# A change to a kernel

A Trainium2 kernel in Tile for eight cores. Each change is traced through the code before it is run; then its result is given, and at the end why.

## The inputs

From the reference program:

~~~python
kernel_name = 'mk_decoder_postln_d1_seqx_r4_52bafe'
~~~

The reference program's inputs, by name, type and shape, before any split over the cores:

~~~text
x: bfloat16 [2, 1024, 256]
ctx_1024: bfloat16 [2, 64, 256]
L0_attn_W_in: bfloat16 [256, 64]
L0_attn_b_in: bfloat16 [64]
L0_attn_W_gate: bfloat16 [256, 256]
L0_attn_b_gate: bfloat16 [256]
L0_attn_W_out: bfloat16 [256, 256]
L0_attn_b_out: bfloat16 [256]
L0_attn_A: bfloat16 [64, 64]
L0_attn_Bm: bfloat16 [64, 64]
L0_attn_C: bfloat16 [256, 64]
L0_attn_D: bfloat16 [256, 64]
L0_xattn_Wq: bfloat16 [256, 256]
L0_xattn_bq: bfloat16 [256]
L0_xattn_Wk: bfloat16 [256, 256]
L0_xattn_bk: bfloat16 [256]
L0_xattn_Wv: bfloat16 [256, 256]
L0_xattn_bv: bfloat16 [256]
L0_xattn_Wo: bfloat16 [256, 256]
L0_xattn_bo: bfloat16 [256]
L0_ffn_Wr: bfloat16 [256, 8]
L0_ffn_br: bfloat16 [8]
L0_ffn_W_up: bfloat16 [4, 256, 682]
L0_ffn_b_up: bfloat16 [4, 682]
L0_ffn_W_down: bfloat16 [8, 682, 256]
L0_ffn_b_down: bfloat16 [8, 256]
~~~

## The kernel

This version passes the check below.

~~~python
import numpy as np
import ml_dtypes
import concourse.bass as bass
from concourse import mybir
from concourse.replica_groups import get_cc_xor_peer_info
A = mybir.AluOpType
ACTF = mybir.ActivationFunctionType
AX = mybir.AxisListType
ET = mybir.EngineType
dt = mybir.dt
F32 = dt.float32
BF = dt.bfloat16
GROUPS = [list(range(8))]
EPS = 1e-5
F = 682
CAP = 256.0
ROUNDS = 6
def input_shard_spec():
    return {
        "x": ("core_a", ("core_b", "hbm"), None),
        "ctx_1024": ("core_a", None, None),
    }
def _tables():
    ident = np.eye(128, dtype=np.float32)
    ones = np.ones((128, 128), np.float32)
    mask = np.zeros((128, 8), np.float32)
    for p in range(128):
        mask[p, p // 16] = 0.25
    selc = np.zeros((128, 16), np.float32)
    for p in range(128):
        selc[p, p % 16] = 1.0
    small = np.concatenate([ident, ones, mask, selc], 1)
    sel = np.zeros((16, 1024), np.float32)
    for b in range(8):
        for m in range(128):
            sel[2 * b + m // 64, b * 128 + m] = -1.0
    pm = np.zeros((8, 64, 24), np.float32)
    for c in range(8):
        for d in range(3):
            j = c - 1 - d
            if j >= 0 and j // 4 == c // 4:
                pm[c, :, d * 8 + j] = 1.0
    f = np.zeros((ROUNDS, 16))
    df = np.zeros((ROUNDS, 16))
    i = np.arange(16)
    f[0] = 2.0 ** (-64 + 4 * (i + 1))
    f[1] = 2.0 ** (4 * (i + 1) / 17.0)
    w = 2.0 ** (4 / 17.0) - 1
    for r in range(2, ROUNDS):
        f[r] = 1 + w * (i + 1) / 17.0
        w = w / 17.0 * (1 + 2.0 ** -16)
    for r in range(ROUNDS):
        df[r] = f[r] - np.concatenate([[2.0 ** -64 if r == 0 else 1.0], f[r][:-1]])
    add = np.concatenate([np.tile((f[2:] - 1).T, (8, 1)), np.tile(df[2:].reshape(1, -1), (128, 1))], 1)
    tf = np.concatenate([np.tile(f.T, (8, 1)), np.tile(df.reshape(1, -1), (128, 1)), add], 1)
    bf = ml_dtypes.bfloat16
    return small.astype(bf), sel.astype(bf), pm.astype(bf), tf.astype(np.float32)
def kernel(tc, ins, outs):
    nc = tc.nc
    out = outs[0]
    small_np, sel_np, pm_np, f32_np = _tables()
    small_d = nc.inline_tensor(small_np, name="tab_small")
    sel_d = nc.inline_tensor(sel_np, name="tab_sel")
    pm_d = nc.inline_tensor(pm_np, name="tab_pm")
    f32_d = nc.inline_tensor(f32_np, name="tab_f32")
    V, S, G, T = nc.vector, nc.scalar, nc.gpsimd, nc.tensor
    NTF = f32_np.shape[1]
    with tc.sbuf_pool(name="sbuf", bufs=1) as sb, tc.psum_pool(name="ps", bufs=7) as pp, tc.psum_pool(name="pd", bufs=1) as pd:
        def t_(shape, dtype, name):
            return sb.tile(shape, dtype, name=name)
        def ps(shape, dtype=F32):
            return pp.tile(shape, dtype, name="bank", tag="bank")
        def mm(o, lhsT, rhs, start, stop):
            T.matmul(o, lhsT=lhsT, rhs=rhs, start=start, stop=stop, skip_group_check=True)
        def flat(ap):
            return ap.rearrange("p a b -> p (a b)")
        x_sb = t_([128, 2, 256], BF, "x_sb")
        tab = t_([128, 280], BF, "tab")
        win = t_([128, 2, 64], BF, "win")
        ch1 = t_([64, 128], BF, "ch1")
        bm = t_([128, 64], BF, "bm")
        cd = t_([128, 2, 128], BF, "cd")
        wg = t_([128, 2, 256], BF, "wg")
        wo1 = t_([128, 2, 256], BF, "wo1")
        ctx = t_([64, 256], BF, "ctx")
        wq = t_([128, 2, 256], BF, "wq")
        wk = t_([128, 2, 256], BF, "wk")
        wv = t_([128, 2, 256], BF, "wv")
        wo2 = t_([128, 2, 256], BF, "wo2")
        wr = t_([128, 2, 8], BF, "wr")
        wup = t_([128, 4, 2, F], BF, "wup")
        wdn = t_([128, 4, 5, 2, 256], BF, "wdn")
        wdl = t_([128, 8, 256], BF, "wdl")
        wupl = t_([128, 2, 2, 128], BF, "wupl")
        brow = t_([26, 128], BF, "brow")
        bul = t_([2, 128], BF, "bul")
        brw = t_([128, 5, 256], BF, "brw")
        pm = t_([64, 3, 8], BF, "pm")
        zz = t_([128, 512], BF, "zz")
        V.memset(zz[:], 0.0)
        V.memset(brw[:, 3], 0.0)
        sel = t_([128, 1024], BF, "sel")
        G.memset(sel[:], 0.0)
        tf = t_([128, NTF], F32, "tf")
        def kt(a):
            return a[:, :].rearrange("(k p) f -> p k f", p=128)
        def row(a):
            return a[:].unsqueeze(0)
        ld = nc.sync.dma_start
        ld(out=ch1[:, 0:64], in_=ins["L0_attn_A"][:, :])
        ld(out=tab[:], in_=small_d[:, :])
        ld(out=x_sb[:], in_=ins["x"][0].rearrange("(t p) h -> p t h", p=128))
        ld(out=bm[64:128, :], in_=ins["L0_attn_Bm"][:, :])
        ld(out=win[:], in_=kt(ins["L0_attn_W_in"]))
        ld(out=brw[0:1, 3, 0:64], in_=row(ins["L0_attn_b_in"]))
        ld(out=cd[:, :, 0:64], in_=kt(ins["L0_attn_C"]))
        ld(out=cd[:, :, 64:128], in_=kt(ins["L0_attn_D"]))
        ld(out=wg[:], in_=kt(ins["L0_attn_W_gate"]))
        pid = nc.sync.partition_id()
        ld(out=pm[:], in_=pm_d[bass.ds(pid, 1), :, :].rearrange("o p f -> (o p) f"))
        ld(out=ctx[:], in_=ins["ctx_1024"][0])
        ld(out=wk[:], in_=kt(ins["L0_xattn_Wk"]))
        ld(out=wv[:], in_=kt(ins["L0_xattn_Wv"]))
        ld(out=wo1[:], in_=kt(ins["L0_attn_W_out"]))
        V.memset(bul[:], 0.0)
        V.memset(brw[:, 0:3], 0.0)
        V.memset(brw[:, 4], 0.0)
        gd = nc.gpsimd.dma_start
        gd(out=brow[0:2, :], in_=ins["L0_attn_b_gate"][:].rearrange("(k p) -> k p", p=128))
        gd(out=brow[2:4, :], in_=ins["L0_xattn_bq"][:].rearrange("(k p) -> k p", p=128))
        gd(out=brow[4:6, :], in_=ins["L0_xattn_bk"][:].rearrange("(k p) -> k p", p=128))
        gd(out=brow[6:26, :], in_=ins["L0_ffn_b_up"][:, 0:640].rearrange("g (k p) -> g k p", p=128))
        for h in range(2):
            gd(out=bul[:, 64 * h:64 * h + 42], in_=ins["L0_ffn_b_up"][:, 640:F].rearrange("(q h) f -> h q f", h=2)[h])
        gd(out=brw[0:1, 0, :], in_=row(ins["L0_attn_b_out"]))
        gd(out=brw[0:1, 1, :], in_=row(ins["L0_xattn_bv"]))
        gd(out=brw[0:1, 2, :], in_=row(ins["L0_xattn_bo"]))
        ld(out=wq[:], in_=kt(ins["L0_xattn_Wq"]))
        ld(out=sel[0:16], in_=sel_d[:, :])
        ld(out=wo2[:], in_=kt(ins["L0_xattn_Wo"]))
        ld(out=brw[0:1, 4, 0:8], in_=row(ins["L0_ffn_br"]))
        ld(out=wr[:], in_=kt(ins["L0_ffn_Wr"]))
        ld(out=tf[:], in_=f32_d[:, :])
        ident = tab[:, 0:128]
        ones = tab[:, 128:256]
        hmask = tab[:, 256:264]
        selc = tab[:, 264:280]
        i64 = tab[0:64, 0:64]
        i64h = tab[64:128, 64:128]
        e_send = t_([64, 16], BF, "e_send")
        e_recv = t_([64, 8, 16], BF, "e_recv")
        p_send = t_([128, 256], F32, "p_send")
        p_recv = t_([128, 256], F32, "p_recv")
        th_send = t_([128, 8], F32, "th_send")
        th_recv = t_([128, 8, 8], F32, "th_recv")
        o_send = t_([128, 2, 256], BF, "o_send")
        o_recv = [t_([128, 8, 256], BF, f"o_recv{i}") for i in range(2)]
        neghalf = t_([128, 1], F32, "neghalf")
        V.memset(neghalf[:], -0.5)
        epst = t_([128, 1], F32, "epst")
        V.memset(epst[:], EPS)
        vbd = t_([128, 8, 34], BF, "vbd")
        V.memset(e_send[:], 0.0)
        V.memset(vbd[:], 0.0)
        V.memset(vbd[0:64, :, 16:17], 1.0)
        V.memset(vbd[64:128, :, 33:34], 1.0)
        mid = [t_([128, 5, 256], BF, f"mid{g}") for g in range(4)]
        midl = [t_([128, 256], BF, f"midl{g}") for g in range(2)]
        V.memset(th_send[:], 0.0)
        mxt = [t_([128, 128], BF, f"mx{t}") for t in range(2)]
        for t in range(2):
            G.memset(mxt[t][:], 0.0)
        with tc.collective(replica_groups=GROUPS,
                           shared_outs=[e_recv[:], p_recv[:], th_recv[:], o_recv[0][:], o_recv[1][:]], sems=5) as cc:
            s_e, s_p, s_t, s_o0, s_o1 = cc.sems
            s_o = [s_o0, s_o1]
            def aux():
                return pd.tile([128, 512], F32, name="dm", tag="dm")
            dm_ps = aux()
            def warm(n):
                mm(dm_ps[:, 0:n], zz[:, 0:128], zz[:, 0:n], True, True)
            man = tc.manual_schedule(engines={ET.PE, ET.Activation, ET.DVE, ET.Pool, ET.SP})
            man.__enter__()
            identf = t_([128, 128], F32, "identf")
            pw = t_([64, 4, 64], BF, "pw")
            tri = t_([64, 2, 64], BF, "tri")
            tru = {4: tri[:, 0], 16: tri[:, 1], 64: pw[:, 3]}
            aa = {1: ch1[:, 0:64], 64: pw[:, 1], 128: pw[:, 2]}
            att = {1: ch1[:, 64:128]}
            for n in (2, 4, 8, 16, 32, 256):
                aa[n] = t_([64, 64], BF, f"a{n}")[:]
            for n in (2, 4, 8, 16, 32, 64, 128, 256, 512):
                att[n] = t_([64, 64], BF, f"at{n}")[:]
            def chain(n):
                p0 = ps([64, 64])
                mm(p0[:], att[n], aa[n], True, True)
                V.tensor_copy(aa[2 * n], p0[:])
                p1 = ps([64, 64])
                mm(p1[:], aa[n], att[n], True, True)
                S.activation(att[2 * n], p1[:], ACTF.Copy)
            def triple(n):
                p_ = ps([64, 64])
                mm(p_[:], att[n], aa[2 * n], True, True)
                V.tensor_copy(tru[n], p_[:])
            G.tensor_copy(pw[:, 0], i64)
            G.tensor_copy(identf[:], ident)
            G.memset(wdl[:], 0.0)
            G.memset(wupl[:], 0.0)
            for g in range(2):
                G.memset(midl[g][:], 1.0)
            dumb = t_([128, 1], F32, "dumb")
            S.activation(dumb[:], neghalf[:], ACTF.Tanh)
            ta_ps = ps([64, 64], BF)
            T.transpose(ta_ps[:], aa[1], i64)
            V.tensor_copy(att[1], ta_ps[:])
            xT = t_([128, 2, 256], BF, "xT")
            def x_t(k):
                xt_ps = ps([128, 256], BF)
                for t in range(2):
                    T.transpose(xt_ps[:, t * 128:(t + 1) * 128], x_sb[:, t, k * 128:(k + 1) * 128], ident)
                if k == 0:
                    V.tensor_copy(xT[:, k], xt_ps[:])
                else:
                    S.activation(xT[:, k], xt_ps[:], ACTF.Copy)
            tb_ps = ps([64, 64], BF)
            T.transpose(tb_ps[:], bm[64:128, :], i64h)
            gt = t_([64, 5, 64], BF, "gt")
            S.activation(gt[:, 0], tb_ps[:], ACTF.Copy)
            chain(1)
            x_t(0)
            x_t(1)
            ba = t_([128, 4, 64], BF, "ba")
            b0_ps = ps([128, 64])
            mm(b0_ps[64:128], gt[:, 0], aa[1], True, True)
            S.activation(ba[64:128, 1], b0_ps[64:128], ACTF.Copy)
            b1_ps = ps([64, 64])
            mm(b1_ps[:], aa[1], gt[:, 0], True, True)
            V.tensor_copy(gt[:, 1], b1_ps[:])
            ut = t_([128, 256], BF, "ut")
            u_ps = [ps([128, 128]), ps([128, 128])]
            for h in range(2):
                hs = slice(h * 128, (h + 1) * 128)
                mm(u_ps[h][64:128, :], win[:, 0], xT[:, 0, hs], True, False)
                mm(u_ps[h][64:128, :], win[:, 1], xT[:, 1, hs], False, False)
                mm(u_ps[h][64:128, :], brw[:, 3, 0:64], ones, False, True)
            chain(2)
            V.tensor_copy(ut[64:128, 0:128], u_ps[0][64:128, :])
            S.activation(ut[64:128, 128:256], u_ps[1][64:128, :], ACTF.Copy)
            b2_ps = ps([128, 2, 64])
            mm(b2_ps[64:128, 0], gt[:, 0], aa[2], True, False)
            mm(b2_ps[64:128, 1], gt[:, 1], aa[2], False, True)
            V.tensor_copy(ba[64:128, 2:4], b2_ps[64:128])
            u4 = ut[64:128, :].rearrange("p (c i) -> p c i", i=4)
            def blocks(p_, src, ws, dst):
                for i in (3, 2, 1, 0):
                    mm(p_[:], ws[i], src[:, :, i], i == 3, i == 0)
                V.tensor_copy(dst, p_[:])
            cdT = t_([128, 256], BF, "cdT")
            cd_ps = ps([128, 256], BF)
            for d in range(2):
                T.transpose(cd_ps[:, d * 128:(d + 1) * 128], cd[:, d], ident)
            chain(4)
            S.activation(cdT[:], cd_ps[:], ACTF.Copy, scale=0.5)
            e1 = t_([64, 64], BF, "e1")
            blocks(ps([64, 64]), u4, [ba[64:128, 3], ba[64:128, 2], ba[64:128, 1], bm[64:128, :]], e1[:])
            e1v = e1[:].rearrange("p (c i) -> p c i", i=4)
            chain(8)
            triple(4)
            g_ps = ps([64, 3, 64])
            mm(g_ps[:, 0], aa[2], gt[:, 0], True, False)
            mm(g_ps[:, 1], aa[2], gt[:, 1], False, False)
            mm(g_ps[:, 2], aa[1], att[2], False, True)
            bcol = t_([128, 28], F32, "bcol")
            b_ps = ps([128, 32], BF)
            T.transpose(b_ps[:, 0:26], brow[:], ident[0:26, 0:26])
            T.transpose(b_ps[:, 26:28], bul[:], ident[0:2, 0:2])
            V.tensor_copy(bcol[:], b_ps[:, 0:28])
            bg2 = t_([128, 2], F32, "bg2")
            V.tensor_scalar(bg2[:], bcol[:, 0:2], 0.5, None, A.mult)
            chain(16)
            e2 = t_([64, 16], BF, "e2")
            blocks(ps([64, 16]), e1v, [tru[4], aa[8], aa[4], i64], e2[:])
            e2v = e2[:].rearrange("p (c i) -> p c i", i=4)
            triple(16)
            chain(32)
            V.tensor_copy(gt[:, 2:5], g_ps[:])
            h_ps = ps([64, 128])
            h3_ps, h2_ps, h1_ps = h_ps[:, 0:4], h_ps[:, 16:32], h_ps[:, 64:128]
            def local(p_, ev, w1, w2, start):
                pv = p_.rearrange("p (b j) -> p b j", j=4)
                mm(pv[:, :, 1:4], i64, ev[:, :, 0:3], start, False)
                mm(pv[:, :, 2:4], w1, ev[:, :, 0:2], False, False)
                mm(pv[:, :, 3:4], w2, ev[:, :, 0:1], False, False)
            local(h1_ps, e1v, aa[4], aa[8], True)
            blocks(ps([64, 4]), e2v, [tru[16], aa[32], aa[16], i64], e_send[:, 0:4])
            cc.remote_dma_broadcast_einops(e_recv[:], e_send[:], remote_sem=s_e, repeat="R p f -> S p R f")
            local(h2_ps, e2v, aa[16], aa[32], False)
            bc = t_([128, 4, 256], BF, "bc")
            bcp = {}
            def bcs(k):
                bcp[k] = p_ = ps([128, 256])
                mm(p_[0:64], [att[1], att[2], gt[:, 4], att[4]][k], cdT[0:64], True, True)
                mm(p_[64:128], gt[:, k], cdT[0:64], True, True)
            def bce(k):
                p_ = bcp[k]
                if k % 2:
                    S.activation(bc[:, k], p_[:], ACTF.Copy)
                elif k:
                    V.tensor_copy(bc[:, k], p_[:])
                else:
                    V.tensor_tensor(bc[64:128, k], p_[64:128], cdT[64:128], A.add)
                    S.activation(bc[0:64, k], p_[0:64], ACTF.Copy)
            chain(64)
            bcs(0)
            cx_ps = ps([128, 2, 64], BF)
            for k in range(2):
                T.transpose(cx_ps[:, k], ctx[:, k * 128:(k + 1) * 128], i64)
            ctxT = t_([128, 2, 2, 64], BF, "ctxT")
            S.activation(ctxT[:], cx_ps[:].unsqueeze(2).to_broadcast([128, 2, 2, 64]), ACTF.Copy)
            chain(128)
            triple(64)
            bcs(1)
            bce(0)
            bcs(2)
            p5 = ps([64, 64])
            mm(p5[:], aa[256], att[256], True, True)
            S.activation(att[512], p5[:], ACTF.Copy)
            bce(1)
            bce(2)
            bcs(3)
            bce(3)
            tg = t_([128, 2, 256], BF, "tg")
            gp = {}
            def gate_mm(d, ks=range(2)):
                if 0 in ks:
                    gp[d] = ps([128, 256])
                for k in ks:
                    mm(gp[d][:], wg[:, k, d * 128:(d + 1) * 128], xT[:, k], k == 0, k == 1)
            def gate_act(d):
                S.activation(tg[:, d], gp[d][:], ACTF.Tanh, bias=bg2[:, d:d + 1], scale=0.5)
            e3 = e_send
            mm(h3_ps[:, 1:4], i64, e3[:, 0:3], False, False)
            mm(h3_ps[:, 2:4], aa[64], e3[:, 0:2], False, False)
            mm(h3_ps[:, 3:4], aa[128], e3[:, 0:1], False, False)
            w3 = [t_([64, 4, 64], BF, f"w3_{d}") for d in range(2)]
            kbd = t_([128, 2, 8, 64], BF, "kbd")
            kT = t_([128, 2, 64], BF, "kT")
            kp = []
            def ctx_k():
                for d in range(2):
                    k_ps = ps([128, 64])
                    for k in range(2):
                        mm(k_ps[:], wk[:, k, d * 128:(d + 1) * 128], ctxT[:, k, 0], k == 0, k == 1)
                    kp.append(k_ps)
            def mk_kbd(d):
                    G.tensor_tensor(kbd[:, d], kT[:, d].unsqueeze(1).to_broadcast([128, 8, 64]),
                                    hmask.unsqueeze(2).to_broadcast([128, 8, 64]), A.mult)
            def wcarry(d, n):
                p_ = ps([64, 256])
                mm(p_[:], att[n], flat(pw[:]), True, True)
                if d == 0:
                    V.tensor_copy(flat(w3[d][:]), p_[:])
                else:
                    S.activation(flat(w3[d][:]), p_[:], ACTF.Copy)
            wcarry(0, 256)
            ctx_k()
            def ctx_v():
                vv_ps = ps([128, 256])
                for k in range(2):
                    mm(vv_ps[:], ctxT[:, k].rearrange("p a b -> p (a b)"), wv[:, k], k == 0, False)
                mm(vv_ps[:], ones, brw[:, 1], False, True)
                vv3 = vv_ps[:].rearrange("p (b c) -> p b c", c=32)
                def evac():
                    S.activation(vbd[0:64, :, 0:16], vv3[0:64, :, 0:16], ACTF.Copy)
                    S.activation(vbd[64:128, :, 17:33], vv3[64:128, :, 16:32], ACTF.Copy)
                return evac
            y_ps = [ps([128, 256]) for d in range(2)]
            yv = [y_ps[d][:].rearrange("p (c i) -> p c i", i=4) for d in range(2)]
            def y_local(d, ks=range(4)):
                ds = slice(d * 128, (d + 1) * 128)
                if 0 in ks:
                    mm(y_ps[d][:], bc[64:128, 0, ds], ut[64:128, :], True, False)
                for k in [k for k in ks if k]:
                    mm(yv[d][:, :, k:4], bc[64:128, k, ds], u4[:, :, 0:4 - k], False, False)
            cc.wait_inc(s_e, 16, acquire=[e_recv[:]])
            c_ps = ps([64, 8])
            for i, w in ((3, i64), (2, aa[64]), (1, aa[128]), (0, tru[64])):
                mm(c_ps[:], w, e_recv[:, :, i], i == 3, i == 0)
            wcarry(1, 512)
            sm = t_([64, 3, 8], F32, "sm")
            V.tensor_tensor(sm[:], c_ps[:].unsqueeze(1).to_broadcast([64, 3, 8]), pm[:], A.mult)
            s3 = t_([64, 3], BF, "s3")
            with nc.allow_low_precision("one non-zero term"):
                V.tensor_reduce(s3[:], sm[:], AX.X, A.add)
            for d in range(2):
                V.tensor_scalar(kT[:, d], kp[d][:], bcol[:, 4 + d:5 + d], None, A.add)
                mk_kbd(d)
            scrap = t_([64, 128], BF, "scrap")
            ld(out=scrap[:], in_=e_recv[:].rearrange("p a b -> p (a b)"))
            for g in range(4):
                ld(out=wup[:, g], in_=ins["L0_ffn_W_up"][g].rearrange("(k p) f -> p k f", p=128))
                for e in range(2):
                    ld(out=wdn[:, g, :, e, :],
                       in_=ins["L0_ffn_W_down"][2 * g + e, 0:640, :].rearrange("(t p) h -> p t h", p=128))
                if g == 0:
                    for q in range(4):
                        h = 64 * (q % 2)
                        ld(out=wdl[h:h + 42, 2 * q:2 * q + 2],
                           in_=ins["L0_ffn_W_down"][2 * q:2 * q + 2, 640:F, :].rearrange("e p h -> p e h"))
                    ld(out=wdl[106:107], in_=ins["L0_ffn_b_down"][:, :].unsqueeze(0))
            y_local(0)
            for d in range(3):
                for b in range(4):
                    w = pw[:, b] if d == 0 else w3[d - 1][:, b]
                    mm(h3_ps[:, b:b + 1], w, s3[:, d:d + 1], False, d == 2 and b == 3)
            h3 = t_([64, 4], BF, "h3")
            V.tensor_copy(h3[:], h3_ps)
            y_local(1, (0,))
            h2v = h2_ps.rearrange("p (b j) -> p b j", j=4)
            for j, w in enumerate((i64, aa[16], aa[32], tru[16])):
                mm(h2v[:, :, j], w, h3[:], False, j == 3)
            h2 = t_([64, 16], BF, "h2")
            V.tensor_copy(h2[:], h2_ps)
            y_local(1, (1, 2, 3))
            h1v = h1_ps.rearrange("p (b j) -> p b j", j=4)
            for j, w in enumerate((i64, aa[4], aa[8], tru[4])):
                mm(h1v[:, :, j], w, h2[:], False, j == 3)
            h1 = t_([64, 64], BF, "h1")
            V.tensor_copy(h1[:], h1_ps)
            for d in range(2):
                gate_mm(d)
                gate_act(d)
                for i in range(4):
                    mm(yv[d][:, :, i], bc[0:64, i, d * 128:(d + 1) * 128], h1[:], False, i == 3)
            S.preload_act_table_set("natural_log_exp_and_others")
            def ln_stats(src):
                st = sb.tile([128, 6], F32, name="st", bufs=6)
                mv = sb.tile([128, 2], F32, name="mv", bufs=6)
                V.bn_stats(st[:], src)
                V.bn_aggr(mv[:], st[:])
                return mv
            def ln_rstd(mv):
                lv = sb.tile([128, 1], F32, name="lv", bufs=6)
                rs = sb.tile([128, 1], F32, name="rs", bufs=6)
                S.activation(lv[:], mv[:, 1:2], ACTF.Ln, bias=epst[:])
                S.activation(rs[:], lv[:], ACTF.Exp, scale=-0.5)
                return rs
            def ln_nm(mv, rs):
                nm = sb.tile([128, 1], F32, name="nm", bufs=4)
                G.tensor_scalar(nm[:], mv[:, 0:1], rs[:], -1.0, A.mult, A.mult)
                return nm
            def ln_apply(src, dst, mv, rs, on_act):
                if not on_act:
                    V.tensor_scalar(dst, src, mv[:, 0:1], rs[:], A.subtract, A.mult)
                else:
                    nm = ln_nm(mv, rs)
                    S.activation(dst, src, ACTF.Identity, bias=nm[:], scale=rs[:])
            def transpose_tok(src, dst, eng, dtype=BF, dst32=None):
                p_ = ps([128, 2, 128], dtype)
                for k in range(2):
                    T.transpose(p_[:, k], src[:, k * 128:(k + 1) * 128], ident if dtype == BF else identf[:])
                if dst32 is not None:
                    S.activation(dst32, p_[:], ACTF.Copy)
                if eng is V:
                    V.tensor_copy(dst, p_[:])
                else:
                    S.activation(dst, p_[:], ACTF.Copy)
            yg = t_([128, 2, 256], BF, "yg")
            x1 = t_([128, 2, 256], F32, "x1")
            x1T = t_([128, 2, 256], BF, "x1T")
            x2 = t_([128, 2, 256], F32, "x2")
            x2Tf = t_([128, 2, 256], F32, "x2Tf")
            wrf = t_([128, 2, 8], F32, "wrf")
            G.tensor_copy(wrf[:], wr[:])
            x2T = t_([128, 2, 256], BF, "x2T")
            qT = t_([128, 2, 256], BF, "qT")
            TS = [slice(0, 128), slice(128, 256)]
            TT = range(2)
            for d in range(2):
                V.scalar_tensor_tensor(yg[:, d], tg[:, d], 1.0, y_ps[d][:], A.add, A.mult)
            r_ps = []
            for t in TT:
                r_ps.append(ps([128, 256]))
                mm(r_ps[t][:], ident, x_sb[:, t], True, False)
                mm(r_ps[t][:], ones, brw[:, 0], False, False)
                for d in range(2):
                    mm(r_ps[t][:], yg[:, d, TS[t]], wo1[:, d], False, d == 1)
            v_evac = ctx_v()
            mv = [ln_stats(r_ps[t][:]) for t in TT]
            rs = [ln_rstd(mv[t]) for t in TT]
            for _ in range(2):
                warm(384)
            x1b = t_([128, 2, 256], BF, "x1b")
            x1lo = t_([128, 2, 256], BF, "x1lo")
            nms = [ln_nm(mv[t], rs[t]) for t in TT]
            for t in TT:
                ln_apply(r_ps[t][:], x1b[:, t], mv[t], rs[t], False)
            for t in TT:
                S.activation(x1[:, t], r_ps[t][:], ACTF.Identity, bias=nms[t][:], scale=rs[t][:])
            for t in TT:
                G.tensor_tensor(x1lo[:, t], x1[:, t], x1b[:, t], A.subtract)
            for t in TT:
                G.memset(o_recv[t][:].bitcast(F32), 0.0)
            transpose_tok(x1b[:, 0], x1T[:, :, TS[0]], V)
            warm(128)
            def qproj(t):
                for d in range(2):
                    q_ps = ps([128, 128])
                    for k in range(2):
                        mm(q_ps[:], wq[:, k, d * 128:(d + 1) * 128], x1T[:, k, TS[t]], k == 0, k == 1)
                    S.activation(qT[:, d, TS[t]], q_ps[:], ACTF.Identity, bias=bcol[:, 2 + d:3 + d])
            mx = mxt
            mT = [t_([128, 128], BF, f"mT{t}") for t in TT]
            pT = [t_([128, 8, 128], BF, f"pT{t}") for t in TT]
            def scores(t, d):
                s_ps = ps([128, 8, 64])
                mm(flat(s_ps[:]), qT[:, d, TS[t]], flat(kbd[:, d]), True, True)
                V.tensor_reduce(mx[t][:, d * 8:(d + 1) * 8], s_ps[:], AX.X, A.max)
            sp = {}
            def st_main(t, d):
                sp[t, d] = ps([128, 4, 128])
                for b in range(4):
                    mm(sp[t, d][:, b], flat(kbd[:, d, 2 * b:2 * b + 2]), qT[:, d, TS[t]], b == 0, False)
            def st_max(t, d):
                for b in range(4):
                    mm(sp[t, d][:, b], sel[:, (d * 4 + b) * 128:(d * 4 + b + 1) * 128], mT[t][:], False, b == 3)
                S.activation(pT[t][:, d * 4:(d + 1) * 4], sp[t, d][:], ACTF.Exp)
            def mx_t(t, eng):
                m_ps = ps([128, 128], BF)
                T.transpose(m_ps[:], mx[t][:], ident)
                if eng is V:
                    V.tensor_copy(mT[t][:], m_ps[:])
                else:
                    S.activation(mT[t][:], m_ps[:], ACTF.Copy)
            rc = [t_([128, 16], F32, f"rc{t}") for t in TT]
            on = [t_([128, 256], BF, f"on{t}") for t in TT]
            oT = [t_([128, 2, 128], BF, f"oT{t}") for t in TT]
            def pv(t):
                o_ps = ps([128, 16, 17])
                for b in range(8):
                    mm(flat(o_ps[:, 2 * b:2 * b + 2]), pT[t][:, b], vbd[:, b], b == 0, b == 7)
                V.reciprocal(rc[t][:], o_ps[:, :, 16])
                V.tensor_tensor(on[t][:].rearrange("p (a b) -> p a b", b=16), o_ps[:, :, 0:16],
                                rc[t][:].unsqueeze(2).to_broadcast([128, 16, 16]), A.mult)
            transpose_tok(x1b[:, 1], x1T[:, :, TS[1]], V)
            qproj(0)
            scores(0, 0)
            scores(0, 1)
            qproj(1)
            v_evac()
            scores(1, 0)
            scores(1, 1)
            mx_t(0, S)
            st_main(0, 0)
            st_main(0, 1)
            st_max(0, 0)
            st_max(0, 1)
            mx_t(1, V)
            st_main(1, 0)
            st_main(1, 1)
            st_max(1, 0)
            st_max(1, 1)
            pv(0)
            r2 = [None, None]
            def resid(t):
                r2[t] = ps([128, 256])
                mm(r2[t][:], ident, x1b[:, t], True, False)
                mm(r2[t][:], ident, x1lo[:, t], False, False)
                mm(r2[t][:], ones, brw[:, 2], False, False)
            resid(0)
            pv(1)
            transpose_tok(on[0][:], oT[0][:], S)
            resid(1)
            for d in range(2):
                mm(r2[0][:], oT[0][:, d], wo2[:, d], False, d == 1)
            transpose_tok(on[1][:], oT[1][:], V)
            for d in range(2):
                mm(r2[1][:], oT[1][:, d], wo2[:, d], False, d == 1)
            mv = [ln_stats(r2[t][:]) for t in TT]
            rs = [ln_rstd(mv[t]) for t in TT]
            for _ in range(4):
                warm(512)
            x2b = t_([128, 2, 256], BF, "x2b")
            for t in TT:
                ln_apply(r2[t][:], x2b[:, t], mv[t], rs[t], False)
            for t in TT:
                ln_apply(r2[t][:], x2[:, t], mv[t], rs[t], True)
            for t in TT:
                transpose_tok(x2b[:, t], x2T[:, :, TS[t]], V)
                warm(512)
            for t in TT:
                transpose_tok(x2[:, t], x2Tf[:, :, TS[t]], S, F32)
            lm = t_([128, 2], F32, "lm")
            le = t_([128, 2, 8], F32, "le")
            lsum = t_([128, 2], F32, "lsum")
            lr = t_([128, 2], F32, "lr")
            P16 = t_([128, 2, 128], F32, "P16")
            P = P16[:].rearrange("p t (e a) -> p t e a", a=16)[:, :, :, 0]
            l_ps = aux()[:, 0:16].rearrange("p (t e) -> p t e", t=2)
            def router():
                for t in TT:
                    mm(l_ps[:, t], ones, brw[:, 4, 0:8], t == 0, False)
                    for k in range(2):
                        mm(l_ps[:, t], x2Tf[:, k, TS[t]], wrf[:, k], False, k == 1)
                V.tensor_reduce(lm[:], l_ps, AX.X, A.max, negate=True)
                for t in TT:
                    S.activation(le[:, t], l_ps[:, t], ACTF.Exp, bias=lm[:, t:t + 1], accum_out=lsum[:, t:t + 1])
                V.reciprocal(lr[:], lsum[:])
                for t in TT:
                    V.tensor_scalar(P16[:, t].rearrange("p (e a) -> p e a", a=16),
                                    le[:, t].unsqueeze(2).to_broadcast([128, 8, 16]), lr[:, t:t + 1], None, A.mult)
            if True:
                ffo = t_([128, 2, 6, 256], BF, "ffo")
                acc = [t_([128, 256], F32, f"acc{t}") for t in TT]
                gtw = t_([128, 2, 8], F32, "gtw")
                half = {}
                pend = []
                def flush():
                    for o, i, b in pend:
                        S.activation(o, i, ACTF.Silu, bias=b)
                    pend.clear()
                def ubank(pair):
                    if not pair:
                        return ps([128, 256])[:], True
                    if "u" in half:
                        return half.pop("u")[:, 1], False
                    half["u"] = ps([128, 2, 256])
                    return half["u"][:, 0], True
                def up(g, f, pair=False):
                    u_, first = ubank(pair)
                    for k in range(2):
                        mm(u_, wup[:, g, k, f * 128:f * 128 + 128], x2T[:, k], first and k == 0, k == 1)
                    pend.append((mid[g][:, f], u_, bcol[:, 6 + g * 5 + f:7 + g * 5 + f]))
                    if not pair:
                        flush()
                def upl(q, pair=False):
                    u_, first = ubank(pair)
                    for k in range(2):
                        mm(u_, wupl[:, q, k], x2T[:, k], first and k == 0, k == 1)
                    pend.append((midl[q][0:106], u_[0:106], bcol[0:106, 26 + q:27 + q]))
                    if not pair:
                        flush()
                for g in range(4):
                    G.tensor_copy(wupl[:, g // 2, :, 64 * (g % 2):64 * (g % 2) + 42], wup[:, g, :, 640:F])
                hold = {}
                def down(g, t, f):
                    if f == 0:
                        hold[g, t] = ps([128, 2, 256])
                    d_ = hold[g, t]
                    if f < 5:
                        mm(flat(d_[:]), mid[g][:, f, TS[t]], flat(wdn[:, g, f]), f == 0, False)
                    else:
                        mm(flat(d_[:]), midl[g // 2][0:107, TS[t]], flat(wdl[0:107, 2 * g:2 * g + 2]), False, True)
                    if f == 5 and g < 3 and (g, t) != (2, 1):
                        S.activation(flat(ffo[:, t, 2 * g:2 * g + 2]), flat(d_[:]), ACTF.Copy)
                def down1(g, t, e):
                    d_ = ps([128, 256])
                    hold[g, t, e] = d_
                    for f in range(6):
                        l = mid[g][:, f, TS[t]] if f < 5 else midl[g // 2][0:107, TS[t]]
                        r = wdn[:, g, f, e] if f < 5 else wdl[0:107, 2 * g + e]
                        mm(d_[:], l, r, f == 0, f == 5)
                def combine(t, es):
                    for e in es:
                        src = (ffo[:, t, e] if e < 4 + 2 * (t == 0) else hold[2, 1][:, e - 4] if e < 6
                               else hold[3, 0][:, e - 6] if t == 0 else hold[3, 1, e - 6][:])
                        prev = x2[:, t] if e == 0 else acc[t][:]
                        V.scalar_tensor_tensor(acc[t][:], src, gtw[:, t, e:e + 1], prev, A.mult, A.add)
                gated = t_([128, 4, 256], F32, "gated")
                def side(es):
                    for e in es:
                        S.activation(gated[:, e], ffo[:, 1, e], ACTF.Identity, scale=gtw[:, 1, e:e + 1])
                        G.tensor_tensor(acc[1][:], gated[:, e], x2[:, 1] if e == 0 else acc[1][:], A.add)
                def gather(t):
                    for arm in tc.SwitchCoreId([ET.Pool], n=128):
                        r = arm.logical % 8
                        base = arm.logical - r
                        if r:
                            to = get_cc_xor_peer_info(arm.logical, r, node_id_4=arm.node_id_4)
                            cc.remote_dma(o_recv[t][:, r], o_send[:, t], remote_sem=s_o[t], pid=to.peer_pid,
                                          routing_id=to.peer_routing_id, dma_engine_mask=to.peer_dma_mask)
                        else:
                            n = sum(bin(get_cc_xor_peer_info(base + q, q, node_id_4=arm.node_id_4).peer_dma_mask).count("1")
                                    for q in range(1, 8))
                            cc.wait_inc(s_o[t], n, acquire=[o_recv[t][:]])
                def send_p():
                    pt_ps = aux()[:, 0:256]
                    for t in TT:
                        T.transpose(pt_ps[:, TS[t]], P16[:, t], identf[:])
                    V.tensor_copy(p_send[:], pt_ps)
                    cc.remote_dma_broadcast_einops(p_recv[:], p_send[:], remote_sem=s_p, rearrange="R (S a) f -> S (R a) f")
                    cc.wait_inc(s_p, 16, acquire=[p_recv[:]])
                    count(tf[:, 0:1])
                scr = t_([128, 256], BF, "scr")
                st8 = {}
                NA = ROUNDS - 2
                grid = t_([128, NA + 16 * NA], F32, "grid")
                def count(thr, dlt=None):
                    cnt = sb.tile([128, 1], BF, name="cnt", bufs=2)
                    with nc.allow_low_precision("counts to 256 are exact"):
                        if dlt is None:
                            V.tensor_scalar(scr[:], p_recv[:], thr, 0.0, A.is_ge, A.add, accum_out=cnt[:])
                        else:
                            V.scalar_tensor_tensor(scr[:], p_recv[:], dlt, thr.to_broadcast([128, 256]), A.subtract, A.is_ge,
                                                   accum_out=cnt[:])
                    st8["cnt"] = cnt
                def search(r):
                    c_ = aux()[:, 0:16]
                    mm(c_, st8["cnt"][:].to_broadcast([128, 128]), selc, True, True)
                    dlt = sb.tile([128, 1], F32, name="dlt", bufs=2)
                    junk = sb.tile([128, 16], F32, name="junk", bufs=2)
                    k = ROUNDS + 16 * r
                    inc = tf[:, k:k + 16] if r < 2 else grid[:, NA + 16 * (r - 2):NA + 16 * (r - 1)]
                    V.scalar_tensor_tensor(junk[:], c_, CAP, inc, A.is_ge, A.mult, accum_out=dlt[:])
                    lo = sb.tile([128, 1], F32, name="lo", bufs=3)
                    base = 2.0 ** -64 if r == 0 else 1.0
                    if r == ROUNDS - 1:
                        V.tensor_tensor(th_send[:, 0:1], dlt[:], st8["lo"][:], A.add)
                        cc.remote_dma_broadcast_einops(th_recv[:], th_send[:], remote_sem=s_t, repeat="R p f -> S p R f")
                        return
                    nxt = sb.tile([128, 1], F32, name="nxt", bufs=2)
                    if r < 2:
                        thr = sb.tile([128, 1], F32, name="thr", bufs=2)
                        V.tensor_scalar(thr[:], dlt[:], base, tf[:, 1:2] if r == 0 else st8["nxt"][:], A.add, A.mult)
                        count(thr[:])
                    else:
                        count(st8["nxt"][:], dlt[:])
                    if r == 0:
                        V.tensor_scalar(lo[:], dlt[:], base, None, A.add)
                        V.tensor_tensor(nxt[:], lo[:], tf[:, 2:3], A.mult)
                    elif r == 1:
                        V.tensor_scalar(lo[:], dlt[:], base, st8["lo"][:], A.add, A.mult)
                        V.tensor_scalar(grid[:], tf[:, NTF - NA * 17:NTF], lo[:], None, A.mult)
                        V.tensor_tensor(nxt[:], lo[:], grid[:, 1:2], A.add)
                    else:
                        V.tensor_tensor(lo[:], dlt[:], st8["lo"][:], A.add)
                        if r + 2 < ROUNDS:
                            V.tensor_tensor(nxt[:], lo[:], grid[:, r:r + 1], A.add)
                    st8["lo"], st8["nxt"] = lo, nxt
                def gates():
                    cc.wait_inc(s_t, 16, acquire=[th_recv[:]])
                    gm = t_([128, 2, 8], F32, "gm")
                    V.tensor_tensor(gm[:], P, th_recv[:, :, 0].unsqueeze(1).to_broadcast([128, 2, 8]), A.is_ge)
                    V.tensor_tensor(gtw[:], gm[:], P, A.mult)
                U = lambda g: [(up, (g, f)) for f in range(5)]
                D = lambda g: [(down, (g, t, f)) for f in range(6) for t in TT]
                def mix(a, b, n):
                    o = []
                    b = list(b)
                    for i, x in enumerate(a):
                        o.append(x)
                        if i % n == n - 1 and b:
                            o.append(b.pop(0))
                    return o + b
                up(0, 0, True)
                up(0, 1, True)
                router()
                for f in range(2, 5):
                    up(0, f, True)
                upl(0, True)
                up(1, 0, True)
                up(1, 1, True)
                flush()
                send_p()
                for f in (2, 3):
                    up(1, f, True)
                flush()
                up(1, 4)
                ops = mix(D(0), U(2) + [(upl, (1,))], 2) + mix(D(1), U(3), 2) + [(down, (g, t, f)) for g, t in ((2, 0), (3, 0), (2, 1)) for f in range(6)]
                ins_at = {}
                for r, i in enumerate((4, 9, 14, 18, 22, 26)):
                    ins_at[i] = lambda r=r: search(r)
                for i, (fn, a) in enumerate(ops):
                    if i in ins_at:
                        ins_at[i]()
                    fn(*a)
                    if (fn, a) == (down, (1, 0, 4)):
                        gates()
                        side((0, 1))
                    if (fn, a) == (down, (1, 1, 5)):
                        side((2, 3))
                S.preload_act_table_set("natural_log_exp_and_others")
                down1(3, 1, 0)
                down1(3, 1, 1)
                combine(0, range(8))
                mv0 = ln_stats(acc[0][:])
                rs0 = ln_rstd(mv0)
                combine(1, (4, 5))
                ln_apply(acc[0][:], o_send[:, 0], mv0, rs0, True)
                gather(0)
                combine(1, (6, 7))
                mv1 = ln_stats(acc[1][:])
                rs1 = ln_rstd(mv1)
                ln_apply(acc[1][:], o_send[:, 1], mv1, rs1, False)
                gather(1)
                outr = out[:, :, :].rearrange("b (c t p) h -> t p (b c) h", t=2, p=128)
                for t in TT:
                    nc.sync.dma_start(out=outr[t, :, 0:1], in_=o_send[:, t:t + 1])
                    nc.sync.dma_start(out=outr[t, :, 1:4], in_=o_recv[t][:, 1:4])
                    (nc.scalar if t else nc.sync).dma_start(out=outr[t, :, 4:8], in_=o_recv[t][:, 4:8])
            man.__exit__(None, None, None)
~~~

## The check

Each version is built for the chip and then run in the instruction-level simulator with its race detector on. The run must end, and the outputs must be finite and agree with the reference within bounds. A version can fail by a data race, a semaphore race, a deadlock, NaN or inf, wrong values, a read of memory that it has not written, or a refusal by the build. The simulator fills memory that was never written with NaN and refuses most reads of bytes that still belong to an earlier tile. Tile gives a tile its slot at its first write; tiles of one tag take their slots in the order in which the code first writes them, while other ready work may be reordered; a deadlock over slots is found when the kernel is built. The race detector takes semaphore waits and drains, with what follows from them, as order. Queue order serves between TensorE's matmuls and transposes, except in the row-tile case below; on another engine it does not order a compute instruction's write after an earlier compute instruction's read, whatever the distance. It also counts as data races, when nothing orders them, two engines on one PSUM bank and 32-partition quadrant, reads included; two matmuls from different row tiles of one tiling mode into one bank and quadrant; and two Pool instructions in which different Q7 cores both read or both write the same 16 partitions, the cores being counted from each operand's start partition. A wait on an engine's compute instruction covers its earlier compute instructions. Most reads of SBUF or PSUM bytes last written under another tensor's name are refused, padding included.

## Change 1, to the kernel above

~~~diff
--- before.py
+++ after.py
@@ -1,3 +1,4 @@
+import math
 import numpy as np
 import ml_dtypes
 import concourse.bass as bass
@@ -157,8 +158,8 @@
         o_recv = [t_([128, 8, 256], BF, f"o_recv{i}") for i in range(2)]
         neghalf = t_([128, 1], F32, "neghalf")
         V.memset(neghalf[:], -0.5)
-        epst = t_([128, 1], F32, "epst")
-        V.memset(epst[:], EPS)
+        etab = t_([128, 2, 8], F32, "etab")
+        V.memset(etab[:], math.e)
         vbd = t_([128, 8, 34], BF, "vbd")
         V.memset(e_send[:], 0.0)
         V.memset(vbd[:], 0.0)
@@ -209,6 +210,7 @@
             for g in range(2):
                 G.memset(midl[g][:], 1.0)
             dumb = t_([128, 1], F32, "dumb")
+            S.preload_act_table_set("exp_and_others")
             S.activation(dumb[:], neghalf[:], ACTF.Tanh)
             ta_ps = ps([64, 64], BF)
             T.transpose(ta_ps[:], aa[1], i64)
@@ -432,7 +434,6 @@
                 gate_act(d)
                 for i in range(4):
                     mm(yv[d][:, :, i], bc[0:64, i, d * 128:(d + 1) * 128], h1[:], False, i == 3)
-            S.preload_act_table_set("natural_log_exp_and_others")
             def ln_stats(src):
                 st = sb.tile([128, 6], F32, name="st", bufs=6)
                 mv = sb.tile([128, 2], F32, name="mv", bufs=6)
@@ -440,10 +441,8 @@
                 V.bn_aggr(mv[:], st[:])
                 return mv
             def ln_rstd(mv):
-                lv = sb.tile([128, 1], F32, name="lv", bufs=6)
                 rs = sb.tile([128, 1], F32, name="rs", bufs=6)
-                S.activation(lv[:], mv[:, 1:2], ACTF.Ln, bias=epst[:])
-                S.activation(rs[:], lv[:], ACTF.Exp, scale=-0.5)
+                G.tensor_scalar(rs[:], mv[:, 1:2], EPS, -0.5, A.add, A.pow)
                 return rs
             def ln_nm(mv, rs):
                 nm = sb.tile([128, 1], F32, name="nm", bufs=4)
@@ -486,13 +485,15 @@
                 for d in range(2):
                     mm(r_ps[t][:], yg[:, d, TS[t]], wo1[:, d], False, d == 1)
             v_evac = ctx_v()
-            mv = [ln_stats(r_ps[t][:]) for t in TT]
-            rs = [ln_rstd(mv[t]) for t in TT]
+            mv, rs, nms = [], [], []
+            for t in TT:
+                mv.append(ln_stats(r_ps[t][:]))
+                rs.append(ln_rstd(mv[t]))
+                nms.append(ln_nm(mv[t], rs[t]))
             for _ in range(2):
                 warm(384)
             x1b = t_([128, 2, 256], BF, "x1b")
             x1lo = t_([128, 2, 256], BF, "x1lo")
-            nms = [ln_nm(mv[t], rs[t]) for t in TT]
             for t in TT:
                 ln_apply(r_ps[t][:], x1b[:, t], mv[t], rs[t], False)
             for t in TT:
@@ -560,6 +561,7 @@
             st_main(1, 1)
             st_max(1, 0)
             st_max(1, 1)
+            S.preload_act_table_set("silu_and_others")
             pv(0)
             r2 = [None, None]
             def resid(t):
@@ -576,15 +578,18 @@
             transpose_tok(on[1][:], oT[1][:], V)
             for d in range(2):
                 mm(r2[1][:], oT[1][:, d], wo2[:, d], False, d == 1)
-            mv = [ln_stats(r2[t][:]) for t in TT]
-            rs = [ln_rstd(mv[t]) for t in TT]
+            mv, rs, nms = [], [], []
+            for t in TT:
+                mv.append(ln_stats(r2[t][:]))
+                rs.append(ln_rstd(mv[t]))
+                nms.append(ln_nm(mv[t], rs[t]))
             for _ in range(4):
                 warm(512)
             x2b = t_([128, 2, 256], BF, "x2b")
             for t in TT:
                 ln_apply(r2[t][:], x2b[:, t], mv[t], rs[t], False)
             for t in TT:
-                ln_apply(r2[t][:], x2[:, t], mv[t], rs[t], True)
+                S.activation(x2[:, t], r2[t][:], ACTF.Identity, bias=nms[t][:], scale=rs[t][:])
             for t in TT:
                 transpose_tok(x2b[:, t], x2T[:, :, TS[t]], V)
                 warm(512)
@@ -592,6 +597,7 @@
                 transpose_tok(x2[:, t], x2Tf[:, :, TS[t]], S, F32)
             lm = t_([128, 2], F32, "lm")
             le = t_([128, 2, 8], F32, "le")
+            lx = t_([128, 2, 8], F32, "lx")
             lsum = t_([128, 2], F32, "lsum")
             lr = t_([128, 2], F32, "lr")
             P16 = t_([128, 2, 128], F32, "P16")
@@ -603,43 +609,27 @@
                     for k in range(2):
                         mm(l_ps[:, t], x2Tf[:, k, TS[t]], wrf[:, k], False, k == 1)
                 V.tensor_reduce(lm[:], l_ps, AX.X, A.max, negate=True)
-                for t in TT:
-                    S.activation(le[:, t], l_ps[:, t], ACTF.Exp, bias=lm[:, t:t + 1], accum_out=lsum[:, t:t + 1])
+                V.tensor_tensor(lx[:], l_ps, lm[:].unsqueeze(2).to_broadcast([128, 2, 8]), A.add)
+                G.tensor_tensor(le[:], etab[:], lx[:], A.pow)
+                V.tensor_reduce(lsum[:], le[:], AX.X, A.add)
                 V.reciprocal(lr[:], lsum[:])
                 for t in TT:
                     V.tensor_scalar(P16[:, t].rearrange("p (e a) -> p e a", a=16),
                                     le[:, t].unsqueeze(2).to_broadcast([128, 8, 16]), lr[:, t:t + 1], None, A.mult)
             if True:
-                ffo = t_([128, 2, 6, 256], BF, "ffo")
+                ffo = t_([128, 2, 4, 256], BF, "ffo")
                 acc = [t_([128, 256], F32, f"acc{t}") for t in TT]
                 gtw = t_([128, 2, 8], F32, "gtw")
-                half = {}
-                pend = []
-                def flush():
-                    for o, i, b in pend:
-                        S.activation(o, i, ACTF.Silu, bias=b)
-                    pend.clear()
-                def ubank(pair):
-                    if not pair:
-                        return ps([128, 256])[:], True
-                    if "u" in half:
-                        return half.pop("u")[:, 1], False
-                    half["u"] = ps([128, 2, 256])
-                    return half["u"][:, 0], True
-                def up(g, f, pair=False):
-                    u_, first = ubank(pair)
+                def up(g, f):
+                    u_ = ps([128, 256])
                     for k in range(2):
-                        mm(u_, wup[:, g, k, f * 128:f * 128 + 128], x2T[:, k], first and k == 0, k == 1)
-                    pend.append((mid[g][:, f], u_, bcol[:, 6 + g * 5 + f:7 + g * 5 + f]))
-                    if not pair:
-                        flush()
-                def upl(q, pair=False):
-                    u_, first = ubank(pair)
+                        mm(u_[:], wup[:, g, k, f * 128:f * 128 + 128], x2T[:, k], k == 0, k == 1)
+                    S.activation(mid[g][:, f], u_[:], ACTF.Silu, bias=bcol[:, 6 + g * 5 + f:7 + g * 5 + f])
+                def upl(q):
+                    u_ = ps([128, 256])
                     for k in range(2):
-                        mm(u_, wupl[:, q, k], x2T[:, k], first and k == 0, k == 1)
-                    pend.append((midl[q][0:106], u_[0:106], bcol[0:106, 26 + q:27 + q]))
-                    if not pair:
-                        flush()
+                        mm(u_[:], wupl[:, q, k], x2T[:, k], k == 0, k == 1)
+                    S.activation(midl[q][0:106], u_[0:106], ACTF.Silu, bias=bcol[0:106, 26 + q:27 + q])
                 for g in range(4):
                     G.tensor_copy(wupl[:, g // 2, :, 64 * (g % 2):64 * (g % 2) + 42], wup[:, g, :, 640:F])
                 hold = {}
@@ -651,7 +641,7 @@
                         mm(flat(d_[:]), mid[g][:, f, TS[t]], flat(wdn[:, g, f]), f == 0, False)
                     else:
                         mm(flat(d_[:]), midl[g // 2][0:107, TS[t]], flat(wdl[0:107, 2 * g:2 * g + 2]), False, True)
-                    if f == 5 and g < 3 and (g, t) != (2, 1):
+                    if f == 5 and g < 2:
                         S.activation(flat(ffo[:, t, 2 * g:2 * g + 2]), flat(d_[:]), ACTF.Copy)
                 def down1(g, t, e):
                     d_ = ps([128, 256])
@@ -662,7 +652,7 @@
                         mm(d_[:], l, r, f == 0, f == 5)
                 def combine(t, es):
                     for e in es:
-                        src = (ffo[:, t, e] if e < 4 + 2 * (t == 0) else hold[2, 1][:, e - 4] if e < 6
+                        src = (ffo[:, t, e] if e < 4 else hold[2, t][:, e - 4] if e < 6
                                else hold[3, 0][:, e - 6] if t == 0 else hold[3, 1, e - 6][:])
                         prev = x2[:, t] if e == 0 else acc[t][:]
                         V.scalar_tensor_tensor(acc[t][:], src, gtw[:, t, e:e + 1], prev, A.mult, A.add)
@@ -752,20 +742,16 @@
                         if i % n == n - 1 and b:
                             o.append(b.pop(0))
                     return o + b
-                up(0, 0, True)
-                up(0, 1, True)
+                up(0, 0)
+                up(0, 1)
                 router()
                 for f in range(2, 5):
-                    up(0, f, True)
-                upl(0, True)
-                up(1, 0, True)
-                up(1, 1, True)
-                flush()
+                    up(0, f)
+                upl(0)
+                up(1, 0)
                 send_p()
-                for f in (2, 3):
-                    up(1, f, True)
-                flush()
-                up(1, 4)
+                for f in range(1, 5):
+                    up(1, f)
                 ops = mix(D(0), U(2) + [(upl, (1,))], 2) + mix(D(1), U(3), 2) + [(down, (g, t, f)) for g, t in ((2, 0), (3, 0), (2, 1)) for f in range(6)]
                 ins_at = {}
                 for r, i in enumerate((4, 9, 14, 18, 22, 26)):
@@ -779,13 +765,13 @@
                         side((0, 1))
                     if (fn, a) == (down, (1, 1, 5)):
                         side((2, 3))
-                S.preload_act_table_set("natural_log_exp_and_others")
                 down1(3, 1, 0)
                 down1(3, 1, 1)
                 combine(0, range(8))
+                combine(1, (4,))
                 mv0 = ln_stats(acc[0][:])
                 rs0 = ln_rstd(mv0)
-                combine(1, (4, 5))
+                combine(1, (5,))
                 ln_apply(acc[0][:], o_send[:, 0], mv0, rs0, True)
                 gather(0)
                 combine(1, (6, 7))
~~~

### Trace

1. Hunks in order.
- `import math` is added.
- `epst` [128,1] is replaced by `etab` [128,2,8] F32, filled with `math.e` by V.
- `exp_and_others` is preloaded before the dummy Tanh; the later preload of `natural_log_exp_and_others` goes.
- `ln_rstd` loses `lv`, Ln and Exp; one Pool `tensor_scalar` (add EPS, pow -0.5) writes `rs`.
- LN1 and LN2 build `mv`, `rs`, `nms` per t, and LN2's ACT apply is written out.
- `silu_and_others` is preloaded after the last `st_max`.
- Router: `lx` [128,2,8] is new; V adds, Pool does pow, V sums.
- `ffo` shrinks to 4 experts; `up`/`upl` take one "bank" tile each, with Silu at once; `half`, `pend`, `flush`, `ubank` go.
- `down` evacuates only g<2; `combine` reads `hold[2, t]` for experts 4 and 5.
- The up calls are reordered, the last table preload goes, and `combine(1, (4, 5))` is split around LN3's statistics.

2. Names. Is anything removed still used? `epst` was read only by the deleted Ln. `neghalf` stays for `S.activation(dumb[:], neghalf[:], ACTF.Tanh)`. `half`, `pend` and `flush` lose every use, and all calls now read `up(g, f)` or `upl(q)`, the tuples `(up, (g, f))` and `(upl, (1,))` among them. `nms` is rebound for LN2 before the activation that reads it. Closed.

3. Activation tables. Every ACT function after each preload, in queue order:
- After `exp_and_others`: Tanh (dummy and gate), Copy, Identity for x1 and qT, Exp in `st_max`. The Trainium skill's ScalarE page puts exp and tanh in that set and cheap functions in every set.
- After `silu_and_others`: Copy in `transpose_tok`, Identity for x2, Silu, Copy into `ffo`, Identity in `side` and in LN3's apply.
- No Exp or Ln remains after it: `ln_rstd` and the router have none.

Could the set name be unknown? The Trainium skill does not list a silu set. The kernel used Silu before, so some set holds it, but its name is not printed; a small risk remains.

4. Pool rstd: `G.tensor_scalar(rs[:], mv[:, 1:2], EPS, -0.5, A.add, A.pow)`. Operands are SBUF F32 [128,1], so the ban on PSUM for Pool is met. The value is (var+eps)^(-0.5), what exp(-0.5·ln(var+eps)) gave. Is pow legal on this engine? The skill does not say, so a residual risk stands. `mv` is written by `V.bn_aggr` first. `ln_nm` then reads `rs` on Pool; both are [128,1] from partition 0, so each Q7 core reads its own partitions, and Tile tracks the dependency.

5. Rotating tags. `st`, `mv`, `rs` have bufs=6 and exactly six calls (2+2+2). `nm` has bufs=4 and five calls: LN1 two, LN2 two, LN3 one (`ln_apply(..., True)` for t=0). The fifth needs the first free; its reader is the x1 activation on ACT, long before. No cycle.

6. LN order. V runs stats 0, aggr 0, stats 1, aggr 1, then `ln_apply` to `x1b`. Pool runs rs0, nm0, rs1, nm1. Pool rs1 waits on V's aggr 1, which waits on nothing from Pool. V's apply waits for rs. ACT waits for nms. Can Pool be stuck earlier? Ahead are `kbd` products, `wrf`, memsets and other early work, none depending on LN1. In LN2, x1lo precedes and feeds `resid`; it depends only on x1 and x1b. Closed.

7. Router. `l_ps` is in the single "dm" bank. V reduces the negated max to `lm` [128,2], then `V.tensor_tensor(lx[:], l_ps, lm...to_broadcast([128, 2, 8]), A.add)` has one PSUM input, within the limit of one. `lx` = l - max ≤ 0. `G.tensor_tensor(le[:], etab[:], lx[:], A.pow)` gives e^lx from three SBUF tiles; `etab` is fully written by the V memset of 2×8 columns. With a positive base there is no NaN, and the maximum entry is 1, so `lsum` ≥ 1. `V.tensor_reduce(lsum[:], le[:], AX.X, A.add)` sums 8 in F32. `pt_ps` needs the dm slot again; its last reader is now V's lx, ahead of the PE transposes through P16. Closed.

8. Does the router's Pool pow wait in a ring? Ahead of it on Pool are the `wupl` copies, which wait for `wup` loads on the SP queue. Those loads wait behind `scrap`, which follows the e_recv exchange. None wait on the router. V waits on pow, PE waits on P16 in `send_p`, and the earlier ups are evacuated by ACT, which no longer has a router instruction. Open.

9. PSUM slots early in FFN: up(0,0), (0,1), (0,2), (0,3), (0,4), upl(0), up(1,0) make seven tiles, each released by its own Silu. up(1,1) takes a slot after the first Silu. Each Silu needs its matmuls and `bcol`, and upl(0)'s also Pool's early memset of `midl`. `first_mm` with k==0 clears only the tile's own bank, where nothing else accumulates. This also closes step 8: ACT waits on PE and on work done early, and of Pool's later work upl's PE waits on wupl only.

10. PSUM slots late: `ops` ends with (2,0), (3,0), (2,1), six matmuls each, followed by two `down1` tiles. None of these five is released before `combine`. Seven slots exist; the two D(1) tiles and the last ups are freed by ACT copies and Silus (`f == 5 and g < 2`). `down1(3,1,1)` is the fifth of these, so the five fit in the seven slots as ACT frees the tiles before them. No later "bank" tile is written. Does ACT stall? `side((0, 1))` waits on `gtw`, from `gates()` issued at `down(1,0,4)`, index 30; search(5) was issued at 26. The search uses aux, V and PE work and `p_recv`, and its last round the Pool broadcast of `th_send`, all issued earlier on every core. No deadlock.

11. Indices. ffo: `2 * g:2 * g + 2` with g in {0,1} reaches 4 of 4. combine(0): e=0..3 from ffo, 4..5 from `hold[2,0][:, 0..1]`, 6..7 from `hold[3,0]`. combine(1): 4 and 5 from `hold[2,1]`, 6 and 7 from `hold[3,1,0]` and `hold[3,1,1]`. Experts 0..3 for t=1 come from `side`, whose adds finish on Pool before V reads `acc[1]`. All eight are added once. V reads held banks while PE writes others. Closed.

12. LN3 and `gather`. rs1 on Pool now follows `gather(0)`. On the core with r=0 Pool sits in `cc.wait_inc(s_o[t], n, ...)` for t=0. Could that close a cycle across cores? The senders take the r≠0 arm and send t=0 from `o_send[:, 0]`, which needs only acc[0], mv0, rs0, nm; they wait on nothing that core 0 issues after its wait. So core 0's wait ends, then rs1 runs, then V writes `o_send[:, 1]`. `rs` there is another slot of the tag, and the wait is for `s_o0` alone. The semaphores and counts are unchanged. V's wait on a Pool instruction after a switch is new, but SP already depended on Pool work inside the switch. Closed.

13. Numerics. `gm` compares P with thresholds searched on P itself, so a change of exp method shifts both alike. Pow in F32 replaces a table with errors of up to about 187 ULP. Boundary tokens might move only at that level.

14. Weighing. No race, cycle or missing write was found; the space shrinks. The riskiest new access is combine's PSUM read of `hold[2, t]`, closed by five held tiles against seven slots and by no later allocation. What remains is whether pow is accepted on Pool and whether the set name exists, each a possible refusal. A pass is forecast.

Verdict before the run: it passes the check (chance of passing: 80 in 100).

### Result

The version was refused by the build.

~~~text
AssertionError: tensor_scalar on nc.gpsimd: op0=add and op1=pow must each be one of bypass, add, subtract, mult, max, min, is_equal, is_gt, is_ge, is_le, is_lt, the Pool engine's TENSOR_SCALAR op set (neuron-cc: NCC_IXCG966 "Instruction engine check failed (Pool)"; a bit-vector op pair is a Vector-engine-only form there, NCC_IBIR766). not_equal and the bit-vector ops run on nc.vector.tensor_scalar; divide, pow, mod and abs_max on neither engine's tensor_scalar
~~~

## Trying a fix

The message refuses a `tensor_scalar` on `nc.gpsimd` with op0=add and op1=pow, because pow is outside the Pool op set; it adds that pow is legal on neither engine's `tensor_scalar`. Only `G.tensor_scalar(rs[:], mv[:, 1:2], EPS, -0.5, A.add, A.pow)`, put into `ln_rstd` by the change, has this pair. Step 4 of the trace left that legality open. Moving the line to V therefore cures nothing. A repair has to supply (var+EPS)^(-0.5) without a pow in any `tensor_scalar` and without Ln or Exp on ACT. The add can stay a `tensor_scalar` on V, and the power can take the `tensor_tensor` form that the router already uses on Pool, with `neghalf` as its exponent tile. `ln_rstd` serves all three norms, so one place suffices; no other printed `tensor_scalar` uses pow.

~~~diff
--- before.py
+++ after.py
@@ -443,5 +443,7 @@
             def ln_rstd(mv):
                 rs = sb.tile([128, 1], F32, name="rs", bufs=6)
-                G.tensor_scalar(rs[:], mv[:, 1:2], EPS, -0.5, A.add, A.pow)
+                ve = sb.tile([128, 1], F32, name="ve", bufs=6)
+                V.tensor_scalar(ve[:], mv[:, 1:2], EPS, None, A.add)
+                G.tensor_tensor(rs[:], ve[:], neghalf[:], A.pow)
                 return rs
             def ln_nm(mv, rs):
~~~

No `tensor_scalar` carries pow any more. `ve` has six calls for six slots and takes the room of the removed `lv`; `neghalf` is fully written at the start, and all three operands are SBUF F32 [128, 1]. The V add follows `bn_aggr` and waits on nothing from Pool. Two risks remain that the first refusal could hide: whether Pool's `tensor_tensor` accepts pow, which the router needs too, and whether `silu_and_others` is a known set name. A pass is more likely than not. Chance of passing: 77 in 100.

The patched version passed the check.

The run confirms the cause: with no pow in a `tensor_scalar` the build goes through, and it accepts pow in Pool's `tensor_tensor`, in `ln_rstd` and in the router; the patched version was not run on a chip. The patch cures the fault and gives up the one-instruction form. The add could stand on Pool too. "waits on nothing from Pool" is false through `bn_aggr`: LN2's `r2` takes in Pool's `x1lo`. The bar on Ln and Exp comes from the change's aim, not the message.

## Why change 1 failed

An operator is legal per engine and instruction form. Both operators of a Pool `tensor_scalar` must come from the set that the message lists, and the build checks this when the instruction is made; the rule comes from the message. Before the change the lines were protected because the power ran as Ln and Exp on ScalarE, and the Pool `tensor_scalar` in `ln_nm` used `A.mult` alone.

On a chip. The build refuses this version, so no program exists and nothing reaches a chip.

The trace in hindsight. Step 4 quoted the deciding line, asked "Is pow legal on this engine?" and left "a residual risk"; step 14 then forecast a pass. The trace checked memory and dtype, but never separated `tensor_scalar` from `tensor_tensor`. The printed code did not settle it: the router spells its `pow` as `G.tensor_tensor` with a whole tile `etab` of `math.e`, but there the constant is the base and the tensor the exponent, the reverse of the refused line, so that spelling does not show that the scalar form lacks `pow`. The operator set itself is printed only in the message. The doubt of step 3 about the name of the silu set was unfounded: the patched version keeps that name and builds.

Step 12 treats `cc.wait_inc` as holding Pool. By default it executes nothing and this core's later uses of the `acquire=` buffers wait, so the feared stall of rs1 does not exist.

Step 6 says that V's aggr 1 in LN1 waits on nothing from Pool. Pool's early `G.tensor_copy(pw[:, 0], i64)` feeds it through `w3`, `h3`, `h1`, `y_ps` and `r_ps`. That copy stands ahead of rs0 on Pool and needs only the loaded table, so no cycle follows.

To carry over. When a change puts a new operator on an engine, check it for that exact instruction form: here `pow` is refused in Pool `tensor_scalar` yet accepted in Pool `tensor_tensor`. An unanswered legality question should weigh on the forecast.
